# A change to a kernel

A Trainium2 kernel in raw Bass. Each change is traced through the code before it is run; then its result is given, and at the end why.

## The inputs

From the reference program:

~~~python
kernel_name = 'mk_macaron_d2_jaxref_r4_c1d1af'
~~~

The reference program's inputs, by name, type and shape:

~~~text
L0_attn_x: float32 [8, 1024, 256]
L0_attn_Wqkv_w: float32 [768, 256]
L0_attn_Wqkv_b: float32 [768]
L0_attn_out_w: float32 [256, 256]
L0_attn_out_b: float32 [256]
L0_attn_gamma_raw: float32 [16]
L0_ffn_w_gate: float32 [704, 256]
L0_ffn_w_up: float32 [704, 256]
L0_ffn_w_down: float32 [256, 704]
L1_attn_w_q: float32 [256, 256]
L1_attn_w_k: float32 [256, 256]
L1_attn_w_v: float32 [256, 256]
L1_attn_w_o: float32 [256, 256]
L1_attn_gate: float32 [16]
L1_attn_memories: float32 [4, 16, 16, 16]
L1_attn_memory_norms: float32 [4, 16, 16]
L1_ffn_W1: float32 [1024, 256]
L1_ffn_b1: float32 [1024]
L1_ffn_W2: float32 [256, 1024]
L1_ffn_b2: float32 [256]
~~~

## The kernel

This version passes the check below. Parts that the changes do not touch are left out, as marked.

~~~python
from contextlib import ExitStack
import concourse.bass as bass
from concourse import mybir
P = 128
D = 256
NT = 64
NS = 16
NF = 704
NG = 2 * NF
FF = 1024
EPS_LN = 1e-5
EPS_A = 1e-6
# ... lines 13 to 20 left out
def macaron(nc, x, wgu, wd, wqkv, bqkv, bv, wo0, bo0, gam, w1, b1, w2, b2, aw, awo, gate, mem, mnorm, cst, out):
    pwd = nc.dram_tensor("pw_scratch", [16, 256], F32, kind="Internal").ap()
    top = ExitStack()
    with top:
        def sb(stack, name, shape, dt=F32):
            return stack.enter_context(nc.sbuf_tensor(name, shape, dt))
        def sem(name):
            return top.enter_context(nc.semaphore("s_" + name))
        PSA = top.enter_context(nc.psum_tensor("ps", [P, 4096], F32))
        PS = [PSA[:, 512 * i:512 * i + 512] for i in range(8)]
# ... lines 31 to 35 left out
        def mm3(e, o, hh, hl, mh, ml, first, last):
            e.matmul(o, hh, mh, start=first, stop=False)
            e.matmul(o, hl, mh, start=False, stop=False)
            return e.matmul(o, hh, ml, start=False, stop=last)
        X = sb(top, "X", [P, NT, D])
        ident = sb(top, "ident", [P, P])
        tri = sb(top, "tri", [P, P])
        par = sb(top, "par", [P, 2])
# ... lines 44 to 52 left out
        XTH = [sb(top, f"XTH{i}", [P, 2, 512], R32) for i in range(2)]
        XTL = [sb(top, f"XTL{i}", [P, 2, 512], R32) for i in range(2)]
# ... lines 55 to 118 left out
        Hl = [sb(f1, f"gHl{i}", [P, 512], R32) for i in range(8)]
        Hf = [sb(f1, f"gHf{i}", [P, 512]) for i in range(4)]
# ... lines 121 to 139 stand in the diff
        MBC = sb(a1, "a1mb", [P, 2, 128])
        TR = sb(a1, "a1tr", [P, 64])
        ON = sb(a1, "a1on", [P, 2, 32])
        a1.close()
# ... lines 144 to 155 left out
        t1.close()
        a1w = ExitStack()
# ... lines 158 to 163 stand in the diff
        d_id, d_tri, d_par, d_g = sem("d_id"), sem("d_tri"), sem("d_par"), sem("d_g")
        s_g1a = sem("g1a")
# ... lines 166 to 169 left out
        s_xn, s_xb, s_xt, s_xh, s_xl = sem("xn"), sem("xb"), sem("xt"), sem("xh"), sem("xl")
# ... lines 171 to 204 left out
        def norm(act, S, i, rows=range(4)):
# ... lines 206 to 230 left out
        def turn_act(act, F, k, bank):
            act.wait_ge(s_xt, 2 * F + k + 1)
            act.activation(XTH[F % 2][:, k, :], bank[:, :], ACT.Copy).then_inc(s_xh, 1)
        def low_dve(dve, F, k, bank):
            dve.wait_ge(s_xh, 2 * F + k + 1)
            dve.tensor_tensor(XTL[F % 2][:, k, :], bank[:, :], XTH[F % 2][:, k, :].bitcast(F32),
                              ALU.subtract).then_inc(s_xl, 1)
        def set_sp(sp):
# ... lines 239 to 243 left out
            sp.dma_start(ident[:, :], cst[0]).then_inc(d_id, 16)
            sp.dma_start(WDN[:, :, :], wd.rearrange("(c p) k -> p c k", p=P)).then_inc(d_wd, 16)
            sp.dma_start(tri[:, :], cst[2]).then_inc(d_tri, 16)
            sp.dma_start(par[:, :], cst[3, :, 0:2]).then_inc(d_par, 16)
            sp.dma_start(gt[:, 0, :], gate.broadcast_to([P, 16])).then_inc(d_g, 16)
# ... lines 249 to 267 left out
        def x_scale(dve, S, i):
            b, g = i % 2, 8 * S + i
            dve.wait_ge(s_xn, 16 * S + i + 1)
            if i == 1:
                dve.wait_ge(s_xl, 2 * (16 * S + i))
# ... lines 273 to 286 left out
        def x_mag(act, S, i, h):
            g = 8 * S + i
            act.wait_ge(s_qxv, g + 1)
            if h == 0 and i:
                act.wait_ge(s_xl, 2 * (16 * S + i))
# ... lines 292 to 305 left out
        def x_turn_pe(pe, S, i, k):
# ... lines 307 to 311 left out
            if F or k:
                pe.wait_ge(s_xl, 2 * F + k)
# ... lines 314 to 338 left out
        def start_dve(dve):
# ... lines 340 to 361 left out
            def low(m):
                k, c0, n = wcol[m]
                sl = slice(128 * c0, 128 * (c0 + n))
# ... lines 365 to 397 left out
        def start_act(act):
# ... lines 399 to 403 left out
            def high(m):
                k, c0, n = wcol[m]
                act.wait_ge(s_wt, m + 1)
                act.activation(WGH[:, k, 128 * c0:128 * (c0 + n)], wbank[m][:, 0:128 * n], ACT.Copy).then_inc(s_wh, 1)
# ... lines 408 to 497 left out
        def ffn0_pe(pe, S):
# ... lines 499 to 537 left out
            for n in range(NT):
# ... lines 539 to 545 left out
                if n + 1 < NT:
                    if j == 3:
                        pe.wait_ge(s_xl, 2 * (16 * S + i + 1) + 2)
# ... lines 549 to 581 left out
        def ffn0_act(act, S):
            tb = 32 * S
            for n in range(NT + 3):
# ... lines 585 to 591 left out
                if 3 <= n < NT + 3:
# ... lines 593 to 599 left out
                    act.activation(HTF[:, :, :].rearrange("p c t -> p (c t)"), turned, ACT.Copy).then_inc(s_he, 1)
# ... lines 601 to 792 left out
        def attn0_set_sp(sp):
# ... lines 794 to 797 left out
            sp.dma_start(bvt[:, :], bv.broadcast_to([P, D])).then_inc(d_a0, 16)
            sp.dma_start(bot[:, :], bo0.broadcast_to([P, D])).then_inc(d_a0, 16)
# ... lines 800 to 805 left out
            for m in range(2):
                rows = slice(64 * m, 64 * m + 64)
                hank = bass.AP(tensor=pwd.tensor, offset=256 * m + 64, ap=[[1, 64], [512, 8], [1, 64]])
                sp.dma_start(hankel[rows, 0:512].rearrange("p (a t) -> p a t", a=8), hank).then_inc(d_hank, 16)
                last = bass.AP(tensor=pwd.tensor, offset=127, ap=[[1, 64], [256, 16], [1, 4]])
                sp.dma_start(hankel[rows, 512:576].rearrange("p (a t) -> p a t", a=16), last).then_inc(d_hank, 16)
# ... lines 812 to 819 left out
        def attn0_set_act(act, n):
            if n < 2:
                act.wait_ge(d_wqkv, 32)
                act.activation(a0WH[:, n, :], KM[0][:, n, 0:768], ACT.Copy).then_inc(s_a0h, 1)
            if n == 2:
                act.wait_ge(s_dt, 1)
                act.activation(DT[:, :, :, :].rearrange("p k q t -> p (k q t)"), PS[3][:, :], ACT.Copy).then_inc(s_dte, 1)
            if n == 3:
                act.wait_ge(s_dt, 2)
                act.activation(KD[:, :], PS[3][:, 0:64].rearrange("p (h t) -> p h t", h=16)[:, :, 0],
                               ACT.Copy).then_inc(s_dte, 1)
        when0 = (10, 11, 12, 13, 14, 15, 16, 17)
        def attn0_set_dve(dve, n):
# ... lines 833 to 836 left out
            if n == 2:
# ... lines 838 to 842 left out
                dve.tensor_tensor(bm[:, 2:4], bq[:, 2:4], par[:, 1:2].broadcast_to([P, 2]), ALU.mult).then_inc(s_bm, 1)
            if n == 3:
                dve.tensor_scalar(par25[:, :], par[:, :], 0.25, None, ALU.mult)
                dve.tensor_copy(bdp[:, 0:16], par[:, 0:1].broadcast_to([P, 16]))
                dve.tensor_copy(bdp[:, 16:32], par[:, 1:2].broadcast_to([P, 16])).then_inc(s_bm, 1)
# ... lines 848 to 863 left out
        def attn0_set_pe(pe, n):
# ... lines 865 to 867 left out
            pe.matmul(PS[3][:, 0:512 if n == 0 else 64], rev[:, :], src, start=True, stop=True).then_inc(s_dt, 1)
# ... lines 869 to 892 left out
        def attn0_take(pe, *name):
            at = ring0[name]
            if at >= 6:
                pe.wait_ge(*emptied0(*order0[at - 6]))
            return PS[at % 6]
        def attn0_proj(pe, i, os):
            F = 16 + i
            for o in os:
                bank = attn0_take(pe, "p", i, o)
                pe.wait_ge(s_xl, 2 * F + 2)
                sl = slice(128 * o, 128 * o + 128)
# ... lines 904 to 907 left out
        def attn0_front(pe, n):
            i, j = n // 4, n % 4
            F = 16 + i
            ts = slice(128 * j, 128 * j + 128)
            bank = attn0_take(pe, "v", n)
# ... lines 913 to 922 left out
        def attn0_proj_act(act, i, os):
# ... lines 924 to 927 left out
            for o in os:
                bank = bank0("p", i, o)
# ... lines 930 to 940 left out
        def attn0_late(dve, i):
            for o in range(2):
# ... lines 943 to 945 left out
                dve.scalar_tensor_tensor(
                    out=QP[i % 2][:, o, :].rearrange("p (j t) -> p j t", j=8),
                    in0=bank0("p", i, o)[:, :].rearrange("p (j t) -> p j t", j=8), scalar=bq[:, o:o + 1],
                    in1=GQ[:, o:o + 1, :].broadcast_to([P, 8, 64]), op0=ALU.add, op1=ALU.mult).then_inc(s_qp, 1)
        def attn0_pe(pe):
            def turn_x(i):
                for k in range(2):
                    bank = attn0_take(pe, "t", i, k)
# ... lines 954 to 958 left out
            def scores(n):
                w = (n // 4) % 2
                banks = [attn0_take(pe, "s", n, q) for q in range(4)]
                for h in range(2):
                    ts = slice(128 * (n % 4) + 64 * h, 128 * (n % 4) + 64 * h + 64)
                    ks = slice(256 * (n % 4) + 128 * h, 256 * (n % 4) + 128 * h + 128)
# ... lines 965 to 972 left out
            def enter(m):
                if m:
                    pe.wait_ge(s_ye, m)
                for h in range(2):
                    j = 2 * m + h
                    if j % 16:
                        pe.wait_ge(s_ss, stated(j - 1))
                        ts = slice(128 * (m % 4) + 64 * h, 128 * (m % 4) + 64 * h + 64)
# ... lines 981 to 1001 left out
            def grow(n):
# ... lines 1003 to 1006 left out
                banks = [PS[7], attn0_take(pe, "u", n) if n % 8 < 7 else None]
                for k in range(2):
                    for q in range(4):
                        for h in range(2 if n % 8 < 7 else 1):
                            rows, gs = slice(64 * h, 64 * h + 64), slice(32 * q, 32 * q + 32)
# ... lines 1012 to 1017 left out
            for n in range(NT + 2):
# ... lines 1019 to 1031 left out
                if n >= 2:
                    bank = attn0_take(pe, "o", n - 2)
# ... lines 1034 to 1047 left out
        def attn0_act(act):
# ... lines 1049 to 1054 left out
            for n in range(NT + 1):
                m = n - 1
                i, j = n // 4, n % 4
                if m >= 0:
# ... lines 1059 to 1061 left out
                    act.activation(a0YT[m % 2][:, :], PS[6][:, 0:256], ACT.Copy).then_inc(s_ye, 1)
# ... lines 1063 to 1077 left out
        def attn0_dve(dve):
# ... lines 1079 to 1081 left out
            def held(n):
                bank = bank0("v", n)
# ... lines 1084 to 1087 left out
                dve.tensor_tensor(Vt[n % 3][:, :], bank[:, 0:256], bvt[:, :], ALU.add).then_inc(s_vt, 1)
# ... lines 1089 to 1106 left out
            def state(j):
                u = j % 4
                dve.wait_ge(s_up, grown(j))
                if j > 2 and j % 16 != 2:
                    dve.wait_ge(s_it, entered(j - 3))
                bank = PS[7] if j % 2 == 0 else bank0("u", j // 2)
                dve.tensor_tensor(
                    (a0S[u] if j % 16 == 0 else a0tmp[j % 2])[:, :, :], bank[:, 0:64].rearrange("p (k v) -> p k v", k=2),
                    bdp[:, :].rearrange("p (o v) -> p o v", o=1).broadcast_to([P, 2, 32]),
                    ALU.mult).then_inc(s_ss, 1)
                if j % 16:
                    dve.wait_ge(s_ss, masked(j))
                    for k in range(2):
                        t = dve.scalar_tensor_tensor(
                            out=a0S[u][:, k, :], in0=a0S[(j - 1) % 4][:, k, :], scalar=GQ[:, k, 63:64],
                            in1=a0tmp[j % 2][:, k, :], op0=ALU.mult, op1=ALU.add)
                    t.then_inc(s_ss, 1)
# ... lines 1124 to 1176 left out
        s_u1, s_ge, s_hh, s_hl, s_d1 = sem("u1"), sem("ge"), sem("hh"), sem("hl"), sem("d1")
        d_out = sem("d_out")
        LAG = 5
        def ffn1_set_sp(sp):
            attn0_end(sp)
            sp.dma_start(B1[:, :], b1).then_inc(d_b1, 16)
            sp.dma_start(B2[:, :], b2.broadcast_to([P, D])).then_inc(d_b1, 16)
# ... lines 1184 to 1227 left out
        def ffn1_set_pool(pool, p):
            n, c = divmod(p, 4)
            dst = (W1T, W2T)[n][:, :, :].rearrange("p k n -> p (k n)")[:, 512 * c:512 * c + 512]
# ... lines 1231 to 1233 left out
            pool.tensor_scalar(dst, ta[0][:, :], 1.0, -1.0, ALU.min, ALU.max).then_inc(s_tw, 1)
# ... lines 1235 to 1243 left out
        def attn1_set_sp(sp):
            ffn1_ready(sp)
            sp.wait_ge(s_xd, 64 * 2 + NT)
            sp.dma_start(VK1[0][:, 0:128], mem.rearrange("p k m e -> p (k m e)")).then_inc(d_a1, 16)
# ... lines 1248 to 1250 left out
        def attn1_set_act(act, n):
# ... lines 1252 to 1256 left out
            act.activation(a1WH[:, k, cs], a1WS[:, k, cs], ACT.Copy).then_inc(s_a1h, 1)
        def attn1_set_dve(dve, n):
            if n == 0:
                dve.wait_ge(d_a1, 32)
# ... lines 1261 to 1266 stand in the diff
                    for k in range(2):
                        c = 36 + 8 * k + b
                        t = dve.tensor_scalar(S0[:, k, c:c + 8:2], MN[:, k, :], par[:, b:b + 1], None, ALU.mult)
                t.then_inc(s_mb, 1)
            if n == 1:
# ... lines 1272 to 1277 stand in the diff
            if n == 2:
                dve.wait_ge(s_g1a, 1)
# ... lines 1280 to 1290 left out
            if n > 3:
                k, cs = part1(n - 4)
                dve.wait_ge(s_a1h, n - 3)
                dve.tensor_tensor(a1WL[:, k, cs], a1WS[:, k, cs], a1WH[:, k, cs].bitcast(F32),
                                  ALU.subtract).then_inc(s_a1l, 1)
        def attn1_set_pool(pool):
            ffn1_ready(pool)
            pool.wait_ge(s_xd, 64 * 2 + NT)
# ... lines 1299 to 1313 stand in the diff
            F = 16 * S + i
            pe.wait_ge(s_xn, F + 1)
            for k in range(2):
                if i:
                    pe.wait_ge(s_xl, 2 * F - 1 + k)
                turn_pe(pe, F, k, PS[2 + k], xf)
        def ffn1_unit(pe, S, m):
            tb = 64 * (S - 3)
            i, f = m // 8, m % 8
            if S == 5 and m == 0:
                for s, v in emptied1(*order1[(len(order1) - 1) // 3 * 3]):
                    pe.wait_ge(s, v)
            if m < 8 * NS:
                F = 16 * S + i
                b = F % 2
                if f == 0:
                    pe.wait_ge(s_xl, 2 * F + 2)
                if m > 1:
                    pe.wait_ge(s_ge, tb + m - 1)
# ... lines 1333 to 1342 left out
            if m >= LAG:
# ... lines 1344 to 1351 left out
                for j in range(4):
                    o = PS[4 + 2 * v + j // 2][:, 256 * (j % 2):256 * (j % 2) + 256]
                    js = slice(128 * j, 128 * j + 128)
# ... lines 1355 to 1357 left out
                                  skip_group_check=True)
                t.then_inc(s_d1, 1)
# ... lines 1360 to 1365 stand in the diff
            u, w = m % 4, m % 8
            act.wait_ge(s_u1, tb + m + 1)
            if m > 3:
                act.wait_ge(s_hl, tb + m - 3)
            act.activation(Hf[u][:, :], PS[m % 2][:, :], ACT.Gelu, bias=B1[:, f:f + 1]).then_inc(s_ge, 1)
            act.wait_ge(s_ge, tb + m + 1)
            if m > 7:
                act.wait_ge(s_d1, tb + m - 7)
            act.activation(Hh[w][:, :], Hf[u][:, :], ACT.Copy).then_inc(s_hh, 1)
            if f == 0 and (0 < i < NS - 1 or i == NS - 1 and S == 3):
                norm(act, *chunk(16 * S + i + 1), (3,))
            if f == 3 and (i + 1 < NS or S == 3):
                if i > 0:
                    act.wait_ge(s_u1, tb + 8 * (i - 1) + 8)
                for k in range(2):
                    turn_act(act, 16 * S + i + 1, k, PS[2 + k])
# ... lines 1382 to 1390 left out
        def ffn1_unit_dve(dve, S, m):
# ... lines 1392 to 1411 left out
            if q >= 0 and q % 8 == 7:
                i = q // 8
                v = i % 2
                dve.wait_ge(s_d1, tb + q + 1)
# ... lines 1416 to 1437 left out
        d_v1 = [sem("d_v1a"), sem("d_v1b")]
        n_pj, n_er, n_el, n_km = sem("n_pj"), sem("n_er"), sem("n_el"), sem("n_km")
        n_vk, n_vke, n_sc, n_am, n_av, n_it = sem("n_vk"), sem("n_vke"), sem("n_sc"), sem("n_am"), sem("n_av"), sem("n_it")
        n_up, n_ss, n_nu, n_lx, n_le, n_rc = sem("n_up"), sem("n_ss"), sem("n_nu"), sem("n_lx"), sem("n_le"), sem("n_rc")
        n_loc, n_rsum, n_wz, n_wx, n_cf = sem("n_loc"), sem("n_rsum"), sem("n_wz"), sem("n_wx"), sem("n_cf")
        n_mo, n_pr, n_p, n_yx, n_yte, n_op = sem("n_mo"), sem("n_pr"), sem("n_p"), sem("n_yx"), sem("n_yte"), sem("n_op")
        FAR = 10
# ... lines 1445 to 1457 stand in the diff
                    yield ("o", n - FAR - 1)
                if n % 8 == 1 and 8 < n < NT + 2:
                    yield ("w", n // 8 - 1)
        ring1 = numbered(slots1())
        order1 = list(ring1)
        pair1 = lambda *name: PSA[:, 1024 * (ring1[name] % 3):1024 * (ring1[name] % 3) + 1024]
        half1 = lambda c, *name: pair1(*name)[:, 512 * c:512 * c + 512]
        def emptied1(kind, n, g=0):
            if kind == "l":
                return ([(n_le, n - 1)] if 0 <= n - 2 < NT else []) + ([(n_yte, n - FAR)] if n > FAR else [])
            return [{"t": (s_xl, 128 + 2 * n + 2), "p": (n_el, 4 * n + 2 * g + 2), "v": (n_vke, n + 1),
                     "s": (n_am, 2 * n + g + 1), "m": (n_pr, 2 * n + g + 1), "o": (s_xd, 256 + n + 1),
                     "w": (n_wz, 7 * n + 1)}[kind]]
        def attn1_ready(e):
            e.wait_ge(s_a1l, 4)
            e.wait_ge(s_mb, 2)
            e.wait_ge(s_v1z, 2)
        def attn1_sp(sp):
            attn1_ready(sp)
            for n in range(NT):
# ... lines 1478 to 1546 stand in the diff
                            c = 128 * k + 64 * h
                            pe.matmul(PS[6][32 * q:32 * q + 32, c:c + 64], VP1[m % 2][:, h, 4 * k + q:256:8],
                                      a1A[:, 256 * q + c:256 * q + c + 64], start=(h == 0 and k == 0), stop=False,
                                      skip_group_check=True)
                for k in range(2):
                    for q in range(4):
                        c = 256 * q + 128 * k
                        t = pe.matmul(PS[6][32 * q:32 * q + 32, 256:384], ON[:, k, :], a1A[:, c:c + 128],
                                      start=False, stop=False, skip_group_check=True)
                t.then_inc(n_av, 1)
# ... lines 1557 to 1564 stand in the diff
                    for k in range(2):
                        for q in range(4):
                            gs = slice(32 * q, 32 * q + 32)
                            c = 512 * (q % 2) + 128 * k + 64 * h
                            t = pe.matmul(banks[q // 2][:, c:c + 64], KM1[i % 2][gs, k, ks], SQ[i % 4][gs, k, ts],
                                          start=True, stop=True)
                            if h == 1 and k == 1 and q % 2 == 1:
                                t.then_inc(n_sc, 1)
            def enter(m):
# ... lines 1574 to 1580 stand in the diff
                    for k in range(2):
                        for q in range(4):
                            gs = slice(32 * q, 32 * q + 32)
                            c = 128 * k + 64 * h
                            pe.matmul(PS[6][gs, c:c + 64], s[gs, k, 0:32], SQ[i % 4][gs, k, ts], start=False,
                                      stop=True, skip_group_check=True)
                    for k in range(2):
                        for q in range(4):
                            gs = slice(32 * q, 32 * q + 32)
                            c = 256 + 64 * h
                            t = pe.matmul(PS[6][gs, c:c + 64], s[gs, k, 32:64], SQ[i % 4][gs, k, ts], start=False,
                                          stop=(k == 1), skip_group_check=True)
# ... lines 1593 to 1599 stand in the diff
                        c = 512 * (q % 2) + 128 * k
# ... lines 1601 to 1609 stand in the diff
                if n < NT:
# ... lines 1611 to 1616 stand in the diff
                    grow(m, 1)
                if n < NT:
# ... lines 1619 to 1627 stand in the diff
                        t = pe.transpose(bank[:, 128 * c:128 * c + 128], NU[p % 2][:, 128 * c:128 * c + 128],
                                         ident[:, :])
                    t.then_inc(n_lx, 1)
                if y >= 0:
                    pe.wait_ge(n_p, 3 * y + 3)
                    for k in range(2):
# ... lines 1634 to 1647 stand in the diff
                                      start=(k == 0), stop=(k == 1))
# ... lines 1649 to 1655 stand in the diff
                        t = pe.matmul(bank[:, 0:64], ones[:, :], raw[:, :, 4:20], start=(c == 0), stop=(c == 7))
                    t.then_inc(n_rsum, 1)
        def attn1_act(act):
            def turn_x(i):
                if i > 1:
                    act.wait_ge(n_vk, 4 * (i - 2) + 4)
                for k in range(2):
                    turn_act(act, 64 + i, k, half1(k, "t", i))
            def proj(i, g):
# ... lines 1665 to 1677 stand in the diff
            def keys(i):
                for k in range(2):
                    act.wait_ge(n_el, 4 * i + 2 + k + 1)
                    if i > 1:
# ... lines 1682 to 1694 stand in the diff
                if n < NT:
                    act.wait_ge(n_vk, n + 1)
# ... lines 1697 to 1703 stand in the diff
                        act.wait_ge(n_lx, m - 1)
                    act.activation(NU[m % 2][:, :], PS[6][:, 0:384], ACT.Copy).then_inc(n_nu, 1)
                if 0 <= p < NT:
# ... lines 1707 to 1709 left out
                    act.activation(L[:, p % 10, :], half1(0, "l", n)[:, 0:384], ACT.Copy).then_inc(n_le, 1)
                if y >= 0:
# ... lines 1712 to 1714 left out
                    act.activation(a1YT[y % 2][:, :], half1(1, "l", n)[:, 0:256], ACT.Copy).then_inc(n_yte, 1)
                if n < NT and j == 0:
                    turn_x(i)
                if n < NT and i < NS:
                    if j in (1, 2):
                        proj(i, j - 1)
                    if j == 3:
                        keys(i)
                if n % 8 == 1 and 8 < n < NT + 2:
                    bt = n // 8 - 1
                    act.wait_ge(n_wz, 7 * bt + 3)
                    act.activation(RM[bt % 2][:, :], RM[bt % 2][:, :], ACT.Exp).then_inc(n_wx, 1)
                if n < NT and j == 1:
                    norm(act, *chunk(64 + i + 1))
        def attn1_dve(dve):
# ... lines 1730 to 1732 left out
            bcm = lambda a: a.rearrange("p (g o b) -> p g o b", o=1, b=2).broadcast_to([P, 8, 4, 2])
            def low(i):
                for k in range(2):
                    low_dve(dve, 64 + i, k, half1(k, "t", i))
# ... lines 1737 to 1753 stand in the diff
                    dve.wait_ge(n_av, n)
                tab = bass.AP(tensor=TR[:, :].tensor, offset=TR[:, :].offset,
                              ap=[list(TR[:, :].ap[0]), [0, 2], [0, 4], [1, 64]])
                dve.tensor_tensor(
                    a1A[:, 512 * g:512 * g + 512].rearrange("p (q a t) -> p q a t", q=2, a=4),
                    pair1("s", n, g).rearrange("p (q c) -> p q c", q=2)[:, :, 0:256].rearrange(
                        "p q (a t) -> p q a t", a=4), tab, ALU.mult).then_inc(n_am, 1)
            def recalled(r, g):
# ... lines 1762 to 1764 left out
                dve.tensor_tensor(
                    PR[r % 2][:, 512 * g:512 * g + 512].rearrange("p (q a e) -> p q a e", q=2, a=16),
                    pair1("m", r, g).rearrange("p (q c) -> p q c", q=2)[:, :, 0:256].rearrange(
                        "p q (a e) -> p q a e", a=16),
                    CF[r % 2][:, 32 * g:32 * g + 32].rearrange("p (q a o) -> p q a o", q=2, o=1).broadcast_to(
# ... lines 1770 to 1772 left out
            for k in range(8):
# ... lines 1774 to 1785 stand in the diff
                    dve.wait_ge(n_wx, bt + 1)
                    dve.tensor_reduce(s2(sx[1][:, :]), vm(R[:, :]), AX, ALU.add).then_inc(n_wz, 1)
                    dve.wait_ge(n_wz, 7 * bt + 4)
                    dve.reciprocal(sx[2][:, :], sx[1][:, :]).then_inc(n_wz, 1)
                    dve.wait_ge(n_wz, 7 * bt + 5)
# ... lines 1791 to 1794 left out
                    dve.wait_ge(n_wz, 7 * bt + 6)
                    dve.tensor_tensor(v3(R[:, :]), v3(R[:, :]), bcm(sx[2][:, :]), ALU.mult).then_inc(n_wz, 1)
                if 0 <= r < NT:
                    bt = r // 8
                    dve.wait_ge(n_rc, 2 * r + 2)
                    dve.wait_ge(n_wz, 7 * bt + 7)
                    if r > 1:
                        dve.wait_ge(n_pr, 2 * (r - 2) + 2)
                    dve.tensor_tensor(CF[r % 2][:, :].rearrange("p (q c) -> p q c", q=4),
                                      RC[:, r % 10, :].rearrange("p (q c) -> p q c", q=4)[:, :, 4:20],
                                      RM[bt % 2][:, :].rearrange("p (q c) -> p q c", q=4), ALU.mult).then_inc(n_cf, 1)
# ... lines 1806 to 1811 stand in the diff
                    dve.wait_ge(n_le, p + 1)
                    if p > 9:
                        dve.wait_ge(n_loc, p - 9)
                        dve.wait_ge(n_cf, p - 9)
                    dve.tensor_scalar(RC[:, p % 10, :].rearrange("p (q c) -> p q c", q=4),
                                      L[:, p % 10, 256:384].rearrange("p (q c) -> p q c", q=4)[:, :, 0:20], EPS_A, None,
                                      ALU.max).then_inc(n_rc, 1)
                    dve.wait_ge(n_rc, 2 * p + 1)
                    dve.reciprocal(RC[:, p % 10, :], RC[:, p % 10, :]).then_inc(n_rc, 1)
                if n < NT and i < NS and j in (1, 2):
                    elu(i, j - 1)
                if y >= 0:
# ... lines 1824 to 1826 left out
                    dve.tensor_tensor(X[:, y, :], pair1("o", y)[:, 0:256], X[:, y, :], ALU.add).then_inc(s_xd, 1)
# ... lines 1828 to 1830 left out
                if n % 8 == 1 and 8 < n < NT + 2:
                    bt = n // 8 - 1
                    R = RM[bt % 2]
                    dve.wait_ge(n_rsum, bt + 1)
                    if bt > 1:
                        dve.wait_ge(n_cf, 8 * (bt - 2) + 8)
                    dve.tensor_scalar(R[:, :], pair1("w", bt)[:, 0:64], 1.0 / 1024.0, None, ALU.mult).then_inc(n_wz, 1)
                    dve.wait_ge(n_wz, 7 * bt + 1)
                    dve.tensor_reduce(s2(sx[0][:, :]), vm(R[:, :]), AX, ALU.max).then_inc(n_wz, 1)
                    dve.wait_ge(n_wz, 7 * bt + 2)
                    dve.tensor_tensor(v3(R[:, :]), v3(R[:, :]), bcm(sx[0][:, :]), ALU.subtract).then_inc(n_wz, 1)
        def attn1_pool(pool):
            for n in range(NT + FAR + 1):
# ... lines 1844 to 1856 stand in the diff
                    y4 = Y[r % 2].rearrange("p (k q f) -> p k q f", k=2, q=4)
# ... lines 1858 to 1862 left out
                        pool.wait_ge(n_yx, r - 1)
# ... lines 1864 to 1869 stand in the diff
            set_sp(sp)
# ... lines 1871 to 1877 left out
        def _(act):
# ... lines 1879 to 1885 left out
            attn1_ready(act)
# ... lines 1887 to 1903 left out
        def _(dve):
# ... lines 1905 to 1911 left out
            attn1_ready(dve)
# ... lines 1913 to 1915 left out
        def _(pe):
# ... lines 1917 to 1919 left out
            attn0_end(pe)
# ... lines 1921 to 1927 stand in the diff
           L0_ffn_w_gate, L0_ffn_w_up, L0_ffn_w_down, L1_attn_w_q, L1_attn_w_k, L1_attn_w_v, L1_attn_w_o,
# ... lines 1929 to 1931 left out
    from concourse.bass_utils import run_bass_kernel_spmd as run
# ... lines 1933 to 1974 left out
~~~

## The check

Each version is built for the chip and then run in the instruction-level simulator with its race detector on. The run must end, and the outputs must be finite and agree with the reference within bounds. A version can fail by a data race, a semaphore race, a deadlock, NaN or inf, wrong values, a read of memory that it has not written, or a refusal by the build. The simulator fills memory that was never written with NaN and refuses most reads of bytes that still belong to an earlier tile. The race detector takes semaphore waits and drains, with what follows from them, as order. Queue order serves between TensorE's matmuls and transposes, except in the row-tile case below; on another engine it does not order a compute instruction's write after an earlier compute instruction's read, whatever the distance. It also counts as data races, when nothing orders them, two engines on one PSUM bank and 32-partition quadrant, reads included; two matmuls from different row tiles of one tiling mode into one bank and quadrant; and two Pool instructions in which different Q7 cores both read or both write the same 16 partitions, the cores being counted from each operand's start partition. A wait on an engine's compute instruction covers its earlier compute instructions. Most reads of SBUF or PSUM bytes last written under another tensor's name are refused, padding included.

## Change 1, to the kernel above

~~~diff
--- before.py
+++ after.py
@@ -121,19 +121,19 @@
         f1.close()
         a1 = ExitStack()
         SQ = [sb(a1, f"a1sq{i}", [P, 2, 512]) for i in range(4)]
-        SK = sb(a1, "a1sk", [P, 2, 512])
+        SK = [sb(a1, f"a1sk{i}", [P, 2, 512]) for i in range(2)]
         KM1 = [sb(a1, f"a1km{i}", [P, 2, 1024]) for i in range(2)]
         a1A = sb(a1, "a1A", [P, 1024])
-        VK1 = [sb(a1, f"a1vk{i}", [P, 768]) for i in range(2)]
+        VK1 = [sb(a1, f"a1vk{i}", [P, 544]) for i in range(2)]
         NU = [sb(a1, f"a1nu{i}", [P, 384]) for i in range(2)]
         PR2 = sb(a1, "a1P2", [P, 1024])
         a1YT = [sb(a1, f"a1YT{i}", [P, D]) for i in range(2)]
-        VP1 = [sb(a1, f"a1vp{i}", [P, 2, 288]) for i in range(2)]
+        VP1 = [sb(a1, f"a1vp{i}", [P, 2, 256]) for i in range(2)]
         CF = [sb(a1, f"a1cf{i}", [P, 64]) for i in range(2)]
         RM = [sb(a1, f"a1rm{i}", [P, 64]) for i in range(2)]
         sx = [sb(a1, f"a1sx{i}", [P, 16]) for i in range(3)]
         S0 = sb(a1, "a1s0", [P, 2, 64])
-        a1S = [sb(a1, f"a1S{i}", [P, 2, 64]) for i in range(4)]
+        a1S = [sb(a1, f"a1S{i}", [P, 2, 64]) for i in range(3)]
         PRY = sb(a1, "a1pry", [P, 1536])
         RC = sb(a1, "a1rc", [P, 10, 80])
         a1WO = sb(a1, "a1wo", [P, 2, D])
@@ -158,6 +158,7 @@
         a1WH = sb(a1w, "a1wh", [P, 2, 768], R32)
         a1WL = sb(a1w, "a1wl", [P, 2, 768], R32)
         L = sb(a1w, "a1l", [P, 10, 384])
+        own = sb(a1w, "a1own", [P, 2, 36])
         PR = [PRY[:, 0:1024], PR2[:, :]]
         Y = [PRY[:, 1024:1280], PRY[:, 1280:1536]]
         a1w.close()
@@ -1261,6 +1262,7 @@
                 dve.wait_ge(d_par, 16)
                 dve.wait_ge(d_tri, 16)
                 dve.wait_ge(s_on, 1)
+                dve.memset(own[:, :, :], 0.0)
                 for b in range(2):
                     dve.tensor_scalar(MBC[:, :, :].rearrange("p k (m b e) -> p (k m) b e", b=2, e=16)[:, :, b, :], MM,
                                       par[:, b:b + 1], None, ALU.mult)
@@ -1272,6 +1274,10 @@
                 for b in range(2):
                     dve.tensor_copy(TR[64 * b:64 * b + 64, :], tri[64 * b:64 * b + 64, 64 * b:64 * b + 64])
                 dve.wait_ge(s_mb, 1)
+                for k in range(2):
+                    for b in range(2):
+                        dve.tensor_copy(own[:, k, 16 * b:16 * b + 16], par[:, b:b + 1].broadcast_to([P, 16]))
+                        dve.tensor_copy(own[:, k, 32 + 2 * k + b:33 + 2 * k + b], par[:, b:b + 1])
                 for s in a1S:
                     t = dve.tensor_copy(s[:, :, :], S0[:, :, :])
                 t.then_inc(s_mb, 1)
@@ -1299,15 +1305,13 @@
             pool.memset(S0[:, :, :], 0.0).then_inc(s_on, 1)
             for v in VP1:
                 pool.memset(v[:, :, :], 0.0)
+            for v in VK1:
+                pool.memset(v[:, 512:544], 1.0)
             pool.memset(ON[:, :, :], 0.0).then_inc(s_v1z, 1)
             pool.wait_ge(s_v1z, 1)
             for k in range(2):
                 for b in range(2):
-                    rows = slice(64 * b, 64 * b + 64)
-                    c = 8 * (32 + 2 * k + b) + 4 * k
-                    for v in VP1:
-                        pool.memset(v[rows, :, c:c + 4], 1.0)
-                    t = pool.memset(ON[rows, k, 2 * k + b:2 * k + b + 1], 1.0)
+                    t = pool.memset(ON[64 * b:64 * b + 64, k, 2 * k + b:2 * k + b + 1], 1.0)
             t.then_inc(s_v1z, 1)
             pool.wait_ge(s_v1z, 2)
         def ffn1_turn(pe, S, i):
@@ -1360,6 +1364,12 @@
         def ffn1_pe(pe, S):
             for m in range(7 if S == 3 else 0, 8 * NS + LAG):
                 ffn1_unit(pe, S, m)
+                if S == 3 and m == 8 * NS - 1:
+                    attn1_ready(pe)
+                    attn1_proj(pe, 0, 0)
+                if S == 3 and m == 8 * NS + 1:
+                    pe.wait_ge(s_ge, 8 * NS)
+                    attn1_proj(pe, 0, 1)
         def ffn1_unit_act(act, S, m):
             tb = 64 * (S - 3)
             i, f = m // 8, m % 8
@@ -1445,13 +1455,16 @@
         before1 = lambda j: 15 * (j // 16) + j % 16
         after1 = lambda j: 15 * (j // 16) + min(j % 16 + 1, 15)
         def slots1():
-            yield from [("p", 0, 0), ("p", 0, 1)]
+            yield from [("p", 0, 1), ("p", 0, 0)]
             for n in range(NT + FAR + 1):
                 i, j = n // 4 + 1, n % 4
                 if n < NT:
-                    yield from [("v", n), ("s", n, 0), ("s", n, 1)]
-                far = [("m", n - FAR, 0), ("m", n - FAR, 1)] if 0 <= n - FAR < NT else []
-                yield from [("l", n), *far] if n < NT else [*far, ("l", n)]
+                    yield ("v", n)
+                if 0 <= n - FAR < NT:
+                    yield from [("m", n - FAR, 0), ("m", n - FAR, 1)]
+                if n < NT:
+                    yield from [("s", n, 0), ("s", n, 1)]
+                yield ("l", n)
                 if n < NT:
                     yield from {0: [("t", i)], 1: [("p", i, 0)], 2: [("p", i, 1)], 3: []}[j if i < NS or j == 0 else 3]
                 if n > FAR:
@@ -1478,69 +1491,66 @@
                 sp.wait_ge(n_vke, n + 1)
                 if n > 1:
                     sp.wait_ge(n_av, n - 1)
-                    sp.wait_ge(n_up, after1(2 * (n - 2) + 1))
                 for m in range(2):
                     for h in range(2):
                         sp.dma_start(VP1[n % 2][64 * m:64 * m + 64, h, 128 * m:128 * m + 128],
-                                     VK1[n % 2][64 * h:64 * h + 64, 128 * m:128 * m + 128]).then_inc(d_v1[n % 2], 16)
+                                     VK1[n % 2][64 * h:64 * h + 64, 256 + 128 * m:384 + 128 * m]).then_inc(d_v1[n % 2], 16)
+        def attn1_take(pe, *name):
+            at = ring1[name]
+            if at >= 3:
+                for s, v in emptied1(*order1[at - 3]):
+                    pe.wait_ge(s, v)
+            return pair1(*name)
+        def attn1_proj(pe, i, g):
+            F = 64 + i
+            bank = attn1_take(pe, "p", i, g)
+            pe.wait_ge(s_xl, 2 * F + 2)
+            for c in range(2):
+                o = 2 * g + c
+                sl = slice(128 * o, 128 * o + 128)
+                for k in range(2):
+                    t = mm3(pe, bank[:, 512 * c:512 * c + 512], a1WH[:, k, sl], a1WL[:, k, sl],
+                            XTH[F % 2][:, k, :], XTL[F % 2][:, k, :], k == 0, k == 1)
+                t.then_inc(n_pj, 1)
         def attn1_pe(pe):
-            def take(*name):
-                at = ring1[name]
-                if at >= 3:
-                    for s, v in emptied1(*order1[at - 3]):
-                        pe.wait_ge(s, v)
-                return pair1(*name)
             def turn_x(i):
-                bank = take("t", i)
+                bank = attn1_take(pe, "t", i)
                 pe.wait_ge(s_xn, 64 + i + 1)
                 for k in range(2):
                     turn_pe(pe, 64 + i, k, bank[:, 512 * k:512 * k + 512], xf)
-            def proj(i, g):
-                F = 64 + i
-                bank = take("p", i, g)
-                pe.wait_ge(s_xl, 2 * F + 2)
-                for c in range(2):
-                    o = 2 * g + c
-                    sl = slice(128 * o, 128 * o + 128)
-                    for k in range(2):
-                        t = mm3(pe, bank[:, 512 * c:512 * c + 512], a1WH[:, k, sl], a1WL[:, k, sl],
-                                XTH[F % 2][:, k, :], XTL[F % 2][:, k, :], k == 0, k == 1)
-                    t.then_inc(n_pj, 1)
             def values_keys(n):
                 i, j = n // 4, n % 4
                 F = 64 + i
                 ts = slice(128 * j, 128 * j + 128)
-                bank = take("v", n)
+                bank = attn1_take(pe, "v", n)
                 for k in range(2):
-                    mm3(pe, bank[:, 0:256], XTH[F % 2][:, k, ts], XTL[F % 2][:, k, ts],
+                    mm3(pe, bank[:, 256:512], XTH[F % 2][:, k, ts], XTL[F % 2][:, k, ts],
                         a1WH[:, k, 512:768], a1WL[:, k, 512:768], k == 0, k == 1)
                 if j == 0:
-                    pe.wait_ge(n_km, i + 1)
-                for h in range(2):
-                    for k in range(2):
-                        c = 256 + 256 * h + 128 * k
-                        ks = slice(256 * j + 128 * h, 256 * j + 128 * h + 128)
-                        t = pe.transpose(bank[:, c:c + 128], KM1[i % 2][:, k, ks], ident[:, :])
+                    pe.wait_ge(n_el, 4 * i + 4)
+                for k in range(2):
+                    t = pe.transpose(bank[:, 128 * k:128 * k + 128], SK[i % 2][:, k, ts], ident[:, :])
                 t.then_inc(n_vk, 1)
             def grow(m, h):
                 j = 2 * m + h
                 if j % 16 == 15:
                     return
-                pe.wait_ge(d_v1[m % 2], 64 * (m // 2) + 64)
                 pe.wait_ge(n_vke, m + 1)
                 if j:
                     pe.wait_ge(n_ss, before1(j))
+                rows = slice(64 * h, 64 * h + 64)
                 for k in range(2):
                     for q in range(4):
-                        c = 256 + 256 * h + 128 * k + 32 * q
-                        t = pe.matmul(PS[7][32 * q:32 * q + 32, 36 * k:36 * k + 36], VK1[m % 2][:, c:c + 32],
-                                      VP1[m % 2][:, h, 4 * k + q:288:8], start=(j % 16 == 0 and k == 0), stop=True,
+                        c = 128 * k + 32 * q
+                        t = pe.matmul(PS[7][32 * q:32 * q + 32, 36 * k:36 * k + 36], VK1[m % 2][rows, c:c + 32],
+                                      VK1[m % 2][rows, 256 + 4 * k + q:544:8], start=(j % 16 == 0 and k == 0), stop=True,
                                       skip_group_check=True)
                 t.then_inc(n_up, 1)
             def values(m):
                 if m:
                     pe.wait_ge(n_nu, m)
                 pe.wait_ge(n_am, 2 * m + 2)
+                pe.wait_ge(d_v1[m % 2], 64 * (m // 2) + 64)
                 for h in range(2):
                     for k in range(2):
                         for q in range(4):
@@ -1557,8 +1567,8 @@
             def scores(n):
                 i, j = n // 4, n % 4
                 if j == 0:
-                    pe.wait_ge(n_el, 4 * i + 2)
-                banks = [take("s", n, g) for g in range(2)]
+                    pe.wait_ge(n_km, i + 1)
+                banks = [attn1_take(pe, "s", n, g) for g in range(2)]
                 for h in range(2):
                     ts = slice(128 * j + 64 * h, 128 * j + 64 * h + 64)
                     ks = slice(256 * j + 128 * h, 256 * j + 128 * h + 128)
@@ -1574,7 +1584,7 @@
                 i = m // 4
                 for h in range(2):
                     j = 2 * m + h
-                    s = a1S[(j - 1) % 4] if j % 16 else S0
+                    s = a1S[(j - 1) % 3] if j % 16 else S0
                     if j % 16:
                         pe.wait_ge(n_ss, before1(j))
                     ts = slice(128 * (m % 4) + 64 * h, 128 * (m % 4) + 64 * h + 64)
@@ -1593,7 +1603,7 @@
                 t.then_inc(n_it, 1)
             def recall(r):
                 tq = slice(128 * (r % 4), 128 * (r % 4) + 128)
-                banks = [take("m", r, g) for g in range(2)]
+                banks = [attn1_take(pe, "m", r, g) for g in range(2)]
                 for k in range(2):
                     for q in range(4):
                         gs = slice(32 * q, 32 * q + 32)
@@ -1601,9 +1611,6 @@
                         t = pe.matmul(banks[q // 2][:, c:c + 128], SQ[(r // 4) % 4][gs, k, tq], MBC[gs, k, :],
                                       start=True, stop=True)
                 t.then_inc(n_mo, 1)
-            pe.wait_ge(s_ge, 8 * NS)
-            proj(0, 0)
-            proj(0, 1)
             pe.wait_ge(s_xd, 64 * 3 + 60)
             for n in range(NT + FAR + 1):
                 m, p, r, y, i, j = n - 1, n - 2, n - FAR, n - FAR - 1, n // 4 + 1, n % 4
@@ -1611,6 +1618,8 @@
                     values_keys(n)
                 if n == 1:
                     pe.wait_ge(s_xd, 64 * 3 + 64)
+                if 0 <= r < NT:
+                    recall(r)
                 if 0 <= m < NT:
                     grow(m, 0)
                     values(m)
@@ -1619,9 +1628,7 @@
                     scores(n)
                 if 0 <= m < NT:
                     enter(m)
-                if n >= NT and r < NT:
-                    recall(r)
-                bank = take("l", n)
+                bank = attn1_take(pe, "l", n)
                 if 0 <= p < NT:
                     pe.wait_ge(n_nu, p + 1)
                     for c in range(3):
@@ -1634,14 +1641,12 @@
                         t = pe.transpose(bank[:, 512 + 128 * k:640 + 128 * k], Y[y % 2][:, 128 * k:128 * k + 128],
                                          ident[:, :])
                     t.then_inc(n_yx, 1)
-                if n < NT and r >= 0:
-                    recall(r)
                 if n < NT and j == 0:
                     turn_x(i)
                 if n < NT and i < NS and j in (1, 2):
-                    proj(i, j - 1)
+                    attn1_proj(pe, i, j - 1)
                 if y >= 0:
-                    bank = take("o", y)
+                    bank = attn1_take(pe, "o", y)
                     pe.wait_ge(n_yte, y + 1)
                     for k in range(2):
                         t = pe.matmul(bank[:, 0:256], a1YT[y % 2][:, 128 * k:128 * k + 128], a1WO[:, k, :],
@@ -1649,7 +1654,7 @@
                     t.then_inc(n_op, 1)
                 if n % 8 == 1 and 8 < n < NT + 2:
                     bt = n // 8 - 1
-                    bank = take("w", bt)
+                    bank = attn1_take(pe, "w", bt)
                     pe.wait_ge(n_le, p + 1)
                     for c in range(8):
                         raw = L[:, (8 * bt + c) % 10, 256:384].rearrange("p (q c) -> p q c", q=4)
@@ -1665,13 +1670,14 @@
                 for c in range(2):
                     o = 2 * g + c
                     bank = half1(c, "p", i, g)
-                    dst = SQ[i % 4][:, o, :] if o < 2 else SK[:, o - 2, :]
+                    dst = SQ[i % 4][:, o, :] if o < 2 else SK[i % 2][:, o - 2, :]
                     act.wait_ge(n_pj, 4 * i + o + 1)
                     if o < 2 and i > 3:
                         act.wait_ge(n_mo, 4 * (i - 4) + 4)
                         act.wait_ge(n_it, 4 * (i - 4) + 4)
-                    if o >= 2 and i:
-                        act.wait_ge(n_km, i)
+                    if o >= 2 and i > 1:
+                        act.wait_ge(n_km, i - 1)
+                        act.wait_ge(n_vk, 4 * (i - 2) + 4)
                     act.activation(dst, bank, ACT.Relu, scale=-1.0).then_inc(n_er, 1)
                     act.wait_ge(n_er, 8 * i + 2 * o + 1)
                     act.activation(dst, dst, ACT.Exp, scale=-1.0).then_inc(n_er, 1)
@@ -1682,13 +1688,14 @@
                         act.wait_ge(n_sc, 8 * (i - 2) + 8)
                     for m in range(2):
                         t = act.activation(KM1[i % 2][:, k, :].rearrange("p (b m t) -> p b m t", b=8, m=2)[:, :, m, :],
-                                           SK[:, k, :].rearrange("p (b t) -> p b t", b=8), ACT.Copy,
+                                           SK[i % 2][:, k, :].rearrange("p (b t) -> p b t", b=8), ACT.Copy,
                                            scale=par[:, m:m + 1])
                 t.then_inc(n_km, 1)
             norm(act, 4, 1)
-            act.wait_ge(s_d1, 8 * NS)
+            act.wait_ge(s_d1, 8 * NS - 6)
             proj(0, 0)
             proj(0, 1)
+            act.wait_ge(s_d1, 8 * NS)
             keys(0)
             for n in range(NT + FAR + 1):
                 m, p, y, i, j = n - 1, n - 2, n - FAR - 1, n // 4 + 1, n % 4
@@ -1697,7 +1704,7 @@
                     if n > 1:
                         act.wait_ge(n_up, after1(2 * (n - 2) + 1))
                         act.wait_ge(d_v1[n % 2], 64 * ((n - 2) // 2) + 64)
-                    act.activation(VK1[n % 2][:, :], pair1("v", n)[:, 0:768], ACT.Copy).then_inc(n_vke, 1)
+                    act.activation(VK1[n % 2][:, 0:512], pair1("v", n)[:, 0:512], ACT.Copy).then_inc(n_vke, 1)
                 if 0 <= m < NT:
                     act.wait_ge(n_it, m + 1)
                     if m > 1:
@@ -1737,17 +1744,17 @@
             def elu(i, g):
                 for c in range(2):
                     o = 2 * g + c
-                    dst = SQ[i % 4][:, o, :] if o < 2 else SK[:, o - 2, :]
+                    dst = SQ[i % 4][:, o, :] if o < 2 else SK[i % 2][:, o - 2, :]
                     dve.wait_ge(n_er, 8 * i + 2 * o + 2)
                     dve.scalar_tensor_tensor(out=dst, in0=half1(c, "p", i, g), scalar=0.0, in1=dst, op0=ALU.max,
                                              op1=ALU.add).then_inc(n_el, 1)
             def state(j):
                 if j % 16 < 15:
                     dve.wait_ge(n_up, after1(j))
-                    if j > 2:
-                        dve.wait_ge(n_it, (j - 3) // 2 + 1)
-                    dve.tensor_copy(a1S[j % 4][:, :, 0:36],
-                                    PS[7][:, 0:72].rearrange("p (k v) -> p k v", k=2)).then_inc(n_ss, 1)
+                    if j > 1:
+                        dve.wait_ge(n_it, (j - 2) // 2 + 1)
+                    dve.tensor_tensor(a1S[j % 3][:, :, 0:36], PS[7][:, 0:72].rearrange("p (k v) -> p k v", k=2),
+                                      own[:, :, :], ALU.mult).then_inc(n_ss, 1)
             def mask(n, g):
                 dve.wait_ge(n_sc, 2 * n + g + 1)
                 if n:
@@ -1774,12 +1781,6 @@
                 stats(dve, 4, 2, k)
             for n in range(NT + FAR + 1):
                 p, r, y, i, j = n - 2, n - FAR, n - FAR - 1, n // 4 + 1, n % 4
-                if 0 < n <= NT:
-                    state(2 * n - 2)
-                    state(2 * n - 1)
-                if n < NT:
-                    mask(n, 0)
-                    mask(n, 1)
                 if n % 8 == 2 and 8 < n < NT + 3:
                     bt = n // 8 - 1
                     R = RM[bt % 2]
@@ -1806,6 +1807,12 @@
                     dve.wait_ge(n_cf, r + 1)
                     recalled(r, 0)
                     recalled(r, 1)
+                if 0 < n <= NT:
+                    state(2 * n - 2)
+                    state(2 * n - 1)
+                if n < NT:
+                    mask(n, 0)
+                    mask(n, 1)
                 if n < NT and j == 0:
                     low(i)
                 if 0 <= p < NT:
@@ -1844,13 +1851,6 @@
                 p, r, i, j = n - 2, n - FAR, n // 4 + 1, n % 4
                 if n < NT and j == 0:
                     spread(pool, *chunk(64 + i + 1))
-                if 0 <= p < NT:
-                    pool.wait_ge(n_rc, 2 * p + 2)
-                    for k in range(2):
-                        v = L[:, p % 10, 128 * k:128 * k + 128].rearrange("p (q b e) -> p q b e", q=4, b=2)
-                        d = RC[:, p % 10, :].rearrange("p (q c o) -> p q c o", q=4, o=1)[:, :, 2 * k:2 * k + 2, :]
-                        t = pool.tensor_tensor(v, v, d.broadcast_to([P, 4, 2, 16]), ALU.mult)
-                    t.then_inc(n_loc, 1)
                 if 0 <= r < NT:
                     pr = PR[r % 2].rearrange("p (a m f) -> p a m f", a=8, m=4)
                     low2, top2 = pr[:, :, 0:2, :], pr[:, :, 2:4, :]
@@ -1864,6 +1864,13 @@
                     pool.tensor_tensor(y4, part(0), part(1), ALU.add).then_inc(n_p, 1)
                     pool.wait_ge(n_p, 3 * r + 2)
                     pool.tensor_tensor(Y[r % 2], Y[r % 2], L[:, r % 10, 0:256], ALU.add).then_inc(n_p, 1)
+                if 0 <= p < NT:
+                    pool.wait_ge(n_rc, 2 * p + 2)
+                    for k in range(2):
+                        v = L[:, p % 10, 128 * k:128 * k + 128].rearrange("p (q b e) -> p q b e", q=4, b=2)
+                        d = RC[:, p % 10, :].rearrange("p (q c o) -> p q c o", q=4, o=1)[:, :, 2 * k:2 * k + 2, :]
+                        t = pool.tensor_tensor(v, v, d.broadcast_to([P, 4, 2, 16]), ALU.mult)
+                    t.then_inc(n_loc, 1)
         block = top.enter_context(nc.Block())
         @block.sync
         def _(sp):
@@ -1921,7 +1928,6 @@
             before_pe(pe)
             ffn0_pe(pe, 2)
             ffn1_pe(pe, 3)
-            attn1_ready(pe)
             attn1_pe(pe)
             ffn1_pe(pe, 5)
 def kernel(L0_attn_x, L0_attn_Wqkv_w, L0_attn_Wqkv_b, L0_attn_out_w, L0_attn_out_b, L0_attn_gamma_raw,
~~~

### Trace

1. The hunks in order.
- Allocation: SK becomes two tiles; VK1 768→544, VP1 288→256 columns, a1S 4→3 slots; new `own` [P,2,36] in a1w.
- `attn1_set_dve`: memset of `own` at n==0, copies into it at n==1.
- `attn1_set_pool`: memset 1.0 of `VK1[:, 512:544]`; VP1 ones removed.
- `ffn1_pe`: `attn1_ready` and `attn1_proj(0,0)` after m=127, `attn1_proj(0,1)` after m=129.
- `slots1`: ("p",0,1) first; "m" slots before "s".
- `attn1_sp`: `n_up` wait removed; source columns 256+128m.
- `values_keys`: V to bank 256:512, SK transposes to 0:256, wait on `n_el`.
- `grow`: operands on `rows` 64h of VK1, output PS[7]; `d_v1` wait moved to `values`.
- `scores` waits `n_km`; a1S index %3; `recall` before `grow(m, 0)` in the step.
- ACT: SK waits, `s_d1` 122 then 128, copy of 0:512.
- DVE: `state` multiplies by `own`, moved after `recalled`. Pool: `n_loc` block last.

2. Space. Per partition: SK +4096, VK1 −1792, VP1 −256, a1S −512, `own` +288, net +1824 bytes. The total cannot be formed, since most allocations are left out.

3. `own`. Is the memset ordered against the copies and earlier users? The memset precedes the instruction carrying `t.then_inc(s_mb, 1)`, and the copies follow `dve.wait_ge(s_mb, 1)`, which covers earlier DVE instructions. The copies hit columns 0:16, 16:32 and 32+2k+b, all disjoint. `state` reads behind `attn1_ready(dve)` with `s_mb >= 2`. Which earlier tensor lay under these bytes, and what waits precede the n==0 call, is left out.

4. VK1 ones. `attn1_set_sp` loads `mem` into `VK1[0][:, 0:128]`; Pool writes 512:544, disjoint. The memsets precede `then_inc(s_v1z, 1)`, and PE passes `attn1_ready`. ACT writes only 0:512. Operand `256+4k+q:544:8`: for k=0,q=0 columns 256…536, 36 elements; for k=1,q=3 columns 263…543, 36 elements. Both match the 36-wide output, last four from the ones.

5. Early projections. ("p",0,1) has ring index 0, banks 0,1; ("p",0,0) index 1, banks 2,3.
- proj(0,0) writes PS[2], PS[3]. These last held the turn of F=63, read by `turn_act` and `low_dve`. `pe.wait_ge(s_xl, 2*64+2)`=130 covers F=63. F=64 was turned at f==3 of i=15 into PS[2+k] as well, and `s_xl`=130 covers exactly its reads.
- `n_pj` order stays o=0,1 then 2,3, matching `4*i+o+1`.
- proj(0,1) writes PS[0], PS[1] after `s_ge >= 128`, the last Gelu read of `PS[m % 2]`.
- ACT writes SQ[0], SK[0] after `s_d1 >= 122` rather than 128. Down units 122…127 still read Hh/Hl[w] with w=2…7. Does SQ[0] or SK[0] alias those? The f1 layout before `Hl` is left out, so the question stays open.
- Deadlock? `attn1_ready(pe)` now sits before units 128…132. The setup calls on ACT and DVE depend on `s_xd >= 192`, not on those units; their call sites are left out.

6. Ring order. PE takes v, m0, m1 (`recall`), s0, s1, l, t/p, o, w, the order `slots1` yields. Step n=13 (j=1, no w): v13 waits three slots back on l12, given l12, t4, o1: `n_le >= 11`, `n_yte >= 2`, from ACT step 12. m(3,0) waits t4 (`s_xl`), m(3,1) waits o1 (`s_xd`), both DVE step 12. s(13,0) waits `n_vke` 14. s(13,1) waits `n_pr` 7 from `recalled(3,0)`, now before `state` on DVE. `grow(12,1)` waits `state(24)`, which follows `recalled(3,·)`, needing `n_mo` from `recall(3)`, already issued. Step 73: m0, m1, l, o follow the same order. No cycle shows.

7. a1S with three slots. `state(j)` overwrites slot j%3, which held j−3, read by `enter` at index j−2, m=(j−2)//2. Wait `n_it >= (j-2)//2+1` covers it: j=5 waits 2, `enter(1)` read a1S[2] at j=3. For j=2, wait 1 is met by `enter(0)` in step 1, `state(2)` runs in step 2. At step n, `state(2n-1)` needs `n_it >= n-1`, from step n−1. Closed by that wait.

8. SK double buffer. ACT overwrites SK[i%2] after `n_km >= i-1` and `n_vk >= 4(i-2)+4`, covering `keys(i-2)` and the transposes of chunk i−2. PE reads after `n_el >= 4i+4`. `n_km >= i+1` implies `n_el >= 4i+4` through `keys`, so SQ is ready for `scores`.

9. Removed waits. VP1 is now read only by `values`, covered by `n_av >= n-1`; `values` gained the `d_v1` wait. VK1 overwrite waits `n_up >= after1(2(n-2)+1)`; for n−2=7, j=15 is skipped and after1=15 covers `grow(7,0)`. Pool: the add reading L[r%10] needs the `n_loc` block for p=r, eight steps earlier on Pool; the waits at 1858–1862 are left out.

10. Row tiles in `grow`. Operands now start at partition 0 (h=0) or 64 (h=1) with K=64, outputs on `PS[7][32q:32q+32]`: tiling 64×32, two row tiles into one bank and quadrant. The Trainium skill, PSUM — Partial Sum Buffer, states that different row tiles may not access one bank together and software must order them. Start partitions of both operands agree, so the tile position is legal.
- `grow(0,1)`, j=1: waits `n_ss >= 1`, from `state(0)`, which waited `n_up >= 1` on the last matmul of `grow(0,0)`. Ordered.
- `grow(1,0)`, j=2: `n_ss >= 2` from `state(1)`, after `n_up >= 2`. Ordered.
- `grow(8,0)`, j=16: j=15 skipped; previous was j=14, h=0. `before1(16)`=15 is `state(14)`. Ordered.
- `grow(63,0)`, j=126: `before1`=119, `state(125)` is the 119th increment. Agreed.
Within one call all matmuls share the row tile. Other PS[7] users before `grow(0,0)` are covered by `s_xd >= 256` at n==1.

11. Accumulation bits. `start=True` at k==0 per quadrant clears the bank; k=1 columns 36:72 overwrite on clear bits, later j accumulate. In the "v" slot, the transposes now share the bank with V at 256:512. The V group ends before the first transpose, whose start clears bits and not data. ACT reads 0:512, all written, after `n_vk`.

12. Values. Output row p of quadrant q is key feature 128k+32q+p, summed over tokens of half h, against V columns 4k+q+8t, t=0…31, then four sums of keys. Before, KM1 masked by `par` and block-placed VP1 gave parity b only columns 16b:16b+16 (VP1 columns 128b…) and ones column 32+2k+b. Unmasked, column t<16 reads V column 4k+q+8t in 0:128, t≥16 in 128:256, the same columns the DMA placed. `own` keeps columns 16b:16b+16 and 32+2k+b on partitions where `par[:, b]` is 1, zero elsewhere. This reproduces the earlier pattern. `state` has one PSUM input and one SBUF input, which is legal.

13. Weighing. No printed line shows a certain fault. The riskiest printed access is the h=1 `grow` write into PS[7], closed by `pe.wait_ge(n_ss, before1(j))`. Open possibilities rest on left-out layout: the SQ/SK writes at `s_d1 >= 122`, the `own` memset over older bytes with allocations shifted, and the space growth. A race from those ranks first among possible failures, but the printed lines point to a pass.

Verdict before the run: it passes the check (chance of passing: 62 in 100).

### Result

The version passed the check. It also gave the right result on a Trainium2 chip.

## Why change 1 passed

A near version failed with a data race:

~~~text
RaceCondition: Serialization hazard (Pool instruction with Q7 core 4 writing SBUF partitions 64-79 then Pool instruction with Q7 core 0 writing SBUF partitions 64-79): the earlier instruction is Pool instruction #765 and engine Pool is only synchronized with Pool instructions through #763 when the current instruction issues; two Q7 cores both reading, or both writing, the same 16 SBUF partitions at the same time can corrupt data and hang the Pool engine (seen on trn2 hardware). Make the Pool engine wait for the earlier instruction's completion before it issues the current one.
Earlier instruction:
[cut]
~~~

From that version to this one:

~~~diff
--- before.py
+++ after.py
@@ -1306,8 +1306,8 @@
             for v in VP1:
                 pool.memset(v[:, :, :], 0.0)
+            for v in VK1:
+                pool.memset(v[:, 512:544], 1.0)
             pool.memset(ON[:, :, :], 0.0).then_inc(s_v1z, 1)
             pool.wait_ge(s_v1z, 1)
-            for v in VK1:
-                pool.memset(v[:, 512:544], 1.0)
             for k in range(2):
                 for b in range(2):
~~~

The fragile place is the new memset of ones, `pool.memset(v[:, 512:544], 1.0)`, in `attn1_set_pool`. It starts at partition 0 and spans 128 partitions, so Q7 core 4 writes partitions 64-79. The later `pool.memset(ON[64 * b:64 * b + 64, k, ...], 1.0)` with b=1 starts at partition 64. Cores are counted from the operand's start, so core 0 writes 64-79.

The deciding rule comes from the check and the message: two Pool cores writing the same 16 partitions need a wait or an explicit drain between them, even where tensors and columns differ. The Trainium skill, GPSIMD Engine Reference, states that consecutive Pool instructions are no barrier between cores.

In the passing version the ones memsets stand before `pool.memset(ON[:, :, :], 0.0).then_inc(s_v1z, 1)`. `pool.wait_ge(s_v1z, 1)` therefore covers them before any start-64 write.

In the near version they stood after that wait. The message says Pool is synchronized only through #763, likely the `ON` zeroing. #765 is likely the ones memset of `VK1[1]`, the second instruction after it. The current instruction is likely the `ON` memset of k=0, b=1. The hazard is real on trn2. The reordered version passed the check and was also right on a chip.

The trace in hindsight. Step 2 miscounts: VP1 is two tiles of [P, 2, 288] cut to [P, 2, 256], which saves 2 × 2 × 32 × 4 = 512 bytes per partition, not 256, so the net growth is 1568 bytes, not 1824. Step 5 says PS[2] and PS[3] last held the turn of F=63; they last held F=64, as the same bullet goes on to show, and the wait on `s_xl` 130 covers both. Neither slip changes the verdict. Steps 10 and 12 (row tiles ordered by `n_ss`, `own` restoring the pattern) carried the forecast. Step 4 saw the ones memsets precede `then_inc(s_v1z, 1)` but set them only against the `mem` load, the ACT copy and the PE read. It never set them against the start-64 `ON` memsets, the race of the near version. Steps 2, 3, 5 and 9 rested on left-out lines. The run settles them for this version: the build had room, and no race showed at the `own` memset, the SQ/SK writes at `s_d1` 122 or the moved `n_loc` block.

To carry over. When a Pool instruction is added or moved, compare its start partition with that of every Pool instruction from which no covering wait or explicit drain separates it. Writes to the same 16 partitions from different start partitions need a covering wait or an explicit drain between them, even into different tensors.
